# A change to a kernel

A Trainium2 kernel in raw Bass. Each change is traced through the code before it is run; then its result is given, and at the end why.

## The inputs

The reference program's inputs, by name, type and shape:

~~~text
x: float32 [16, 64, 128]
ctx_1024: float32 [16, 64, 128]
mask_BxS2_ik0: int32 [16, 64]
L0_xattn_w_q: float32 [128, 128]
L0_xattn_w_kv: float32 [128, 256]
L0_xattn_w_proj: float32 [128, 128]
L0_xattn_b_proj: float32 [128]
L0_xattn_g_x: float32 [128]
L0_xattn_b_x: float32 [128]
L0_xattn_g_kv: float32 [128]
L0_xattn_b_kv: float32 [128]
L0_ffn_Wq: float32 [16, 128, 64]
L0_ffn_Wk: float32 [16, 128, 64]
L0_ffn_Wv: float32 [16, 8, 128, 64]
L0_ffn_Wo: float32 [16, 8, 64, 128]
L0_ffn_Wsel_v: float32 [16, 8, 128]
L0_ffn_Wsel_o: float32 [16, 8, 128]
L0_ffn_ln1_g: float32 [128]
L0_ffn_ln1_b: float32 [128]
L0_ffn_ln2_g: float32 [128]
L0_ffn_ln2_b: float32 [128]
L0_ffn_W1: float32 [128, 512]
L0_ffn_b1: float32 [512]
L0_ffn_W2: float32 [512, 128]
L0_ffn_b2: float32 [128]
~~~

## The kernel

This version passes the check below. Parts that the changes do not touch are left out, as marked.

~~~python
from contextlib import ExitStack
import numpy as np
import concourse.bass as bass
from concourse import mybir
F32 = mybir.dt.float32
F32R = mybir.dt.float32r
BF16 = mybir.dt.bfloat16
I32 = mybir.dt.int32
ALU = mybir.AluOpType
ACT = mybir.ActivationFunctionType
AX_X = mybir.AxisListType.X
P = 128
BATCH, SEQ, DIM = 16, 64, 128
TILES = BATCH * SEQ // P
XH, XD = 16, 8
H, HD, E = 16, 64, 8
HP = H // 2
# ... lines 18 to 24 left out
SPLITS = 3
# ... lines 26 to 28 left out
C_ID, C_BLK, C_COS, C_SIN, C_RANK, C_END = 0, 128, 132, 164, 196, 204
C_COLS, C_ROWS = C_END, C_END + 16
C_ALL = C_ROWS + 3 * DIM
def constants():
    c = np.zeros((P, C_END), np.float32)
    c[:, C_ID:C_ID + P] = np.eye(P)
    own = np.arange(P)[:, None] // XD % 4 == np.arange(4)[None]
    c[:, C_BLK:C_BLK + 4] = own * np.float32(XD ** -0.5)
    inv = 10000.0 ** (-np.arange(HALF_ROT, dtype=np.float32) / HALF_ROT)
    angle = (np.arange(P) % SEQ).astype(np.float32)[:, None] * inv[None].astype(np.float32)
# ... lines 39 to 42 left out
    row = np.arange(P)
    sel = np.zeros((P, 2, E, P), np.float32)
    for pair in range(2):
        for e in range(E):
            for half in range(2):
                rows = (row // 32 == 2 * pair + half) & (row % 32 < 8 * SPLITS) & (row % 8 == e)
                sel[rows, pair, e, half * HD:(half + 1) * HD] = 1
# ... lines 50 to 59 left out
    def __init__(self, sem, per, first=0):
        self.sem, self.per, self.first = sem, per, first
    def at(self, i, k=None):
        return i * self.per + (self.per if k is None else k) + self.first
class QuarterCount:
    def __init__(self, shared, last, per):
        self.shared, self.last, self.per = shared, last, per
    def of(self, n):
        return self.last if n == QUARTERS - 1 else self.shared
    def at(self, n, k=None):
        before = 0 if n == QUARTERS - 1 else n * self.per
        return self.of(n), before + (self.per if k is None else k)
class Room:
    def __init__(self, hat, nT, kT, v, qd, p, mx, att, rc, o, oT, X, X0, X1):
        self.hat, self.nT, self.kT, self.v, self.qd, self.p, self.mx = hat, nT, kT, v, qd, p, mx
        self.att, self.rc, self.o, self.oT, self.X, self.X0, self.X1 = att, rc, o, oT, X, X0, X1
def layout(inputs, const):
# ... lines 77 to 83 left out
    cols[:, 8:12] = ff["b1"].reshape(4, P).T
    rows = [np.broadcast_to(a["L0_" + n], (P, DIM)) for n in ("xattn_b_proj", "ffn_ln2_g", "ffn_ln2_b")]
    out = {
# ... lines 87 to 89 left out
        "Wv": ff["Wv"].transpose(2, 0, 1, 3).reshape(P, H, E * HD),
        "Wo": ff["Wo"].reshape(HP, 2, E, HD, DIM).transpose(1, 3, 0, 2, 4).reshape(P, H, E * HD),
        "Wsel": np.concatenate([ff[n].reshape(H * E, DIM).T for n in ("Wsel_v", "Wsel_o")], 1),
        "W1": ff["W1"], "W2": ff["W2"].reshape(4, P, DIM).transpose(1, 0, 2),
        "params": np.concatenate([const, cols] + rows, 1),
    }
    return {n: np.ascontiguousarray(t) for n, t in out.items()}
def build(nc, x, ctx_in, mask, w_x, Wq, Wk, Wv, Wo, Wsel, W1, W2, const_params, const_sel, const_fill, const_idb,
          out):
    st = ExitStack()
    with st:
        def sb(name, shape, dt=F32):
            return st.enter_context(nc.sbuf_tensor(name, shape, dt))
        def sem(name, per=1, first=0):
            return Count(st.enter_context(nc.semaphore(name)), per, first)
        def quarter_sem(name, per=1):
            shared, last = (st.enter_context(nc.semaphore(name + end)) for end in ("", "_last"))
            return QuarterCount(shared, last, per)
        params = sb("params", [P, C_ALL])
        cst = params[:, 0:C_END]
        ident = cst[:, C_ID:C_ID + P]
# ... lines 111 to 118 left out
        Wq_sb = sb("Wq_sb", [P, H, HD])
        Wk_sb = sb("Wk_sb", [P, H, HD])
# ... lines 121 to 125 left out
        rows = params[:, C_ROWS:C_ROWS + 3 * DIM].rearrange("p (a d) -> p a d", a=3)
# ... lines 127 to 134 left out
        oT_all = sb("oT_all", [P, HP, TILES * P])
# ... lines 136 to 145 left out
        x_v = sb("x_v", [P, XH, XD + 1])
        x_qd = sb("x_qd", [P, 2, 2, 2, SEQ])
        x_p = sb("x_p", [P, XH, SEQ])
        x_mx = sb("x_mx", [P, XH])
        x_att = sb("x_att", [P, XH, SEQ])
        late_w = sb("late_w", [P, 16, P])
        x_rc = sb("x_rc", [P, XH])
        x_o = sb("x_o", [P, XH, XD])
        x_oT = sb("x_oT", [P, P])
        f_bn = sb("f_bn", [P, 6])
        f_mv = sb("f_mv", [P, 2])
        f_ve = sb("f_ve", [P, 3])
        x2_s = sb("x2_s", [P, DIM])
        gate_next = sb("gate_next", [P, 2, H, E])
        srcT = sb("srcT", [P, 2, P])
        srcT_hi = sb("srcT_hi", [P, 2, P], F32R)
        srcT_lo = sb("srcT_lo", [P, 2, P], F32R)
        sg = sb("sg", [P, 2 * H, E])
        lg_e = sb("lg_e", [P, 2 * H, E])
        top = sb("top", [P, 2, 2 * H])
        eq = sb("eq", [P, 2 * H, E])
        oh1 = sb("oh1", [P, 2 * H, E])
        oh2 = sb("oh2", [P, 2 * H, E])
        l2 = lg_e
        kk = sb("kk", [P, 2 * H])
        gate = sb("gate", [P, 2, 2, H, E])
        go3 = sb("go3", [P, QUADS, 4, 4, E], BF16)
        go_n = sb("go_n", [P, H, E])
# ... lines 174 to 180 stand in the diff
        tail_mv = sb("tail_mv", [P, 2, QUARTERS, QT, 2])
        tail_ve = sb("tail_ve", [P, 2, QUARTERS, 2, QT])
        with ExitStack() as phase_1:
            def sb_1(name, shape, dt=F32):
                return phase_1.enter_context(nc.sbuf_tensor(name, shape, dt))
            wv_hi = sb_1("wv_hi", [P, H, E * HD], F32R)
            wv_lo = sb_1("wv_lo", [P, H, E * HD], F32R)
            qk = sb_1("qk", [P, 2 * H, HD])
            kT = sb_1("kT", [P, HP, P])
            p_f = sb_1("p_f", [P, H, SEQ])
        with ExitStack() as arrival:
            big_w = arrival.enter_context(nc.sbuf_tensor("big_w", [P, H, E * HD], F32))
        wo_lo = sb("wo_lo", [P, H, E * HD], F32R)
        wo_hi = sb("wo_hi", [P, H, E * HD], F32R)
        g_hi = sb("g_hi", [P, 4, HTOK], F32R)
# ... lines 196 to 202 stand in the diff
        W1_sb = late_w[:, 8:12, :].rearrange("p h s -> p (h s)")
        W2_sb = late_w[:, 12:16, :]
        ps = st.enter_context(nc.psum_tensor("ps", [P, 8, 512], F32))
        Y = [ps[:, 0, :], ps[:, 1, :]]
        A = ps[:, 2:4, :].rearrange("p a b -> p (a b)")
        T = ps[:, 4:6, :].rearrange("p a b -> p (a b)")
        X = ps[:, 6:8, :].rearrange("p a b -> p (a b)")
        X0, X1 = ps[:, 6, :], ps[:, 7, :]
        room = Room(hat=x_hat, nT=x_nT, kT=x_kT, v=x_v, qd=x_qd, p=x_p, mx=x_mx, att=x_att, rc=x_rc,
                    o=x_o, oT=x_oT, X=X, X0=X0, X1=X1)
        spare = qk[:].rearrange("p h n -> p (h n)")
        beside_room = Room(
            hat=spare[:, 0:2 * P].rearrange("p (a d) -> p a d", a=2),
# ... lines 216 to 222 stand in the diff
        go_quads = go_n[:].rearrange("p (q h) e -> p q h e", q=QUADS)
        def go_part(k):
# ... lines 225 to 233 stand in the diff
            return beside_room if isinstance(j, int) and j == 1 else room
        loads = {n: sem("ld_" + n) for n in
                 ["sel", "x", "ctx", "mask", "vec", "xw", "qk", "wsel", "ff", "idb"]}
        ld_wv = [sem(f"ld_wv{k}") for k in range(H // 2)]
        ld_wo = [sem(f"ld_wo{k}") for k in range(HP)]
        wv_rounded, wv_split, wv_split_dve = sem("wv_rounded"), sem("wv_split"), sem("wv_split_dve")
        set_dve, set_pool = sem("set_dve"), sem("set_pool")
        HEAD_TILES = 2
        xs_bn, xs_mv, xs_r, xs_hat = sem("xs_bn"), sem("xs_mv"), sem("xs_r", 9), sem("xs_hat", 2)
        xs_tp, xs_n, xs_proj = sem("xs_tp"), sem("xs_n", 2), sem("xs_proj")
        xs_qk, xs_sa, xs_s = sem("xs_qk", 3), sem("xs_sa"), sem("xs_s")
        xs_mx, xs_e, xs_pt = sem("xs_mx"), sem("xs_e"), sem("xs_pt")
        xs_att, xs_pv, xs_rc, xs_o = sem("xs_att"), sem("xs_pv"), sem("xs_rc"), sem("xs_o")
        xs_ot, xs_otc, xs_pj, xs_x2 = sem("xs_ot"), sem("xs_otc"), sem("xs_pj"), sem("xs_x2")
        xs_b, xs_keep = sem("xs_b"), sem("xs_keep")
        fs_bn, fs_mv, fs_r, fs_src = sem("fs_bn"), sem("fs_mv"), sem("fs_r", 4), sem("fs_src")
        g_tp, g_srcT, g_g, g_lg, g_top = sem("g_tp"), sem("g_srcT"), sem("g_g"), sem("g_lg"), sem("g_top", 11)
        g_one, g_sig, g_gate = sem("g_one"), sem("g_sig"), sem("g_gate", 2)
        f_srcT, f_gate, f_q, f_k, f_qkev = sem("f_srcT"), sem("f_gate"), sem("f_q"), sem("f_k"), sem("f_qkev", 2)
        f_low = sem("f_low")
        f_go, f_gt, f_got, f_rot = sem("f_go", 5), sem("f_gt"), sem("f_got"), sem("f_rot", 4)
# ... lines 255 to 262 stand in the diff
        ORDER = (0, 3, 4, 1, 5, 6, 2, 7)
        PER_PAIR = E - DIRECT
        SPLIT_STEPS = HP * PER_PAIR
        LATE = 2
        VEC_LOADS, FF_LOADS = 2, 2
        p_res, p_bc, p_gm, p_main = sem("p_res"), sem("p_bc", STEPS), sem("p_gm", STEPS), sem("p_main", STEPS)
        wo_rounded, wo_split, p_hi = sem("wo_rounded"), sem("wo_split"), sem("p_hi", SPLIT_STEPS)
        p_lo, p_low = sem("p_lo", SPLIT_STEPS), sem("p_low", SPLIT_STEPS)
        WO_PIECES = H // 2
        TAIL_SHIFT = 31
        AHEAD = 4
        def early_tails(s, at, tail):
            for n in range(2):
                if s - TAIL_SHIFT * n in at:
                    tail(n, at.index(s - TAIL_SHIFT * n))
        def late_tails(steps, tail):
            for k in range(steps):
                tail(QUARTERS - 2, k)
                tail(QUARTERS - 1, k)
        def direct(s):
            return ORDER[s % E] < DIRECT
        def splits(s):
            return sum(not direct(t) for t in range(s + 1))
        t_acc, t_rt, t_bn, t_mv = [quarter_sem(*a) for a in (("t_acc",), ("t_rt",), ("t_bn", QT), ("t_mv", QT))]
        t_r, t_z, t_zt, t_y1 = [quarter_sem(*a) for a in (("t_r", 2), ("t_z", QT), ("t_zt",), ("t_y1",))]
        t_h, t_relu, t_o = [quarter_sem(*a) for a in (("t_h", 4), ("t_relu", 4), ("t_o",))]
        t_z2, t_z2t, u_bn = [quarter_sem(*a) for a in (("t_z2",), ("t_z2t",), ("u_bn", QT))]
# ... lines 290 to 292 left out
        def first(i):
            return isinstance(i, int) and i == 0
# ... lines 295 to 300 left out
        acc = [ps[:, 0, :], ps[:, 5, :]]
        BC = [ps[:, 1, :], ps[:, 6, :], ps[:, 7, :]]
        def tail_banks(n):
            a, h0, h1 = (1, 6, 7) if n == QUARTERS - 1 else (4, 2, 3)
            return ps[:, a, 0:QTOK], [ps[:, h0, 0:QTOK], ps[:, h1, 0:QTOK]]
        def columns(n):
            return slice(n % 2 * QTOK, (n % 2 + 1) * QTOK)
        att_flat, qT_flat = att[:, :, :].rearrange("p h s -> p (h s)"), q_T[:].rearrange("p k s -> p (k s)")
# ... lines 309 to 311 left out
        z_t = x_p[:, 0:8, :].rearrange("p h s -> p (h s)")
        z2_t = x_qd[:].rearrange("p b a h s -> p (b a h s)").rearrange("p (t d) -> p t d", t=HT)
        @block.sync
        def _(sp):
# ... lines 316 to 332 left out
            for k in range(HP):
                sp.wait_ge(f_y.sem, f_y.at(TILES - 1, 2 * k + 2))
                sp.dma_start(big_w[:, 2 * k:2 * k + 2, :], Wo[:, 2 * k:2 * k + 2, :]).then_inc(ld_wo[k].sem, 16)
            for n in range(QUARTERS):
                sp.wait_ge(*u_out.at(n))
                tiles = slice(n * QT, (n + 1) * QT)
# ... lines 339 to 342 left out
        def _(pe):
            def x_transpose(j):
                r = at_room(j)
                pe.wait_ge(xs_hat.sem, xs_hat.at(j))
                pe.transpose(r.X0[:, 0:P], r.hat[:, 0, :], ident)
                pe.transpose(r.X0[:, P:2 * P], r.hat[:, 1, :], ident).then_inc(xs_tp.sem, 1)
# ... lines 349 to 355 left out
            def x_scores(j, half):
# ... lines 357 to 361 left out
                def eight_heads(g0, g1):
                    for k in range(4):
                        pair, b = k // 2, k % 2
                        for g in (g0, g1):
                            at = SEQ * (2 * (2 * g + pair) + b)
                            mm = pe.matmul(r.X[:, at:at + SEQ],
                                           r.qd[32 * g:32 * g + 32, b, pair].rearrange("p h s -> p (h s)"),
                                           r.kT[32 * g:32 * g + 32, SEQ * b:SEQ * b + SEQ], start=False,
                                           stop=(g % 2 == 1 and k == 3), skip_group_check=True)
                    return mm
                if half == 0:
# ... lines 373 to 381 left out
            def x_ptrans(j):
                r = at_room(j)
                pe.wait_ge(xs_e.sem, xs_e.at(j))
                for k in range(8):
                    mm = pe.transpose(r.X[:, P * k:P * k + P], r.p[:, 2 * k:2 * k + 2, :].rearrange(
                        "p h s -> p (h s)"), ident)
                mm.then_inc(xs_pt.sem, 1)
            def x_values(j, half):
                r = at_room(j)
                if half == 0:
                    pe.wait_ge(xs_att.sem, xs_att.at(j))
                for k in range(XH // 2 * half, XH // 2 * (half + 1)):
                    for b in range(2):
                        h = (k + XH // 2 * b) % XH
                        rows = slice(SEQ * b, SEQ * b + SEQ)
                        mm = pe.matmul(x_o_bank(r, h)[rows, (XD + 1) * (h % 8):(XD + 1) * (h % 8 + 1)],
                                       r.att[rows, h, :], r.v[rows, h, :], start=True, stop=True)
                if half == 1:
                    mm.then_inc(xs_pv.sem, 1)
            def x_otrans(j):
                r = at_room(j)
                pe.wait_ge(xs_o.sem, xs_o.at(j))
                pe.transpose(r.X1[:, 0:P], r.o[:, :, :].rearrange("p h d -> p (h d)"), ident).then_inc(xs_ot.sem, 1)
# ... lines 405 to 408 left out
            def g_transpose(g):
                pe.wait_ge(fs_src.sem, fs_src.at(g))
                pe.transpose(X1[:, 3 * P:4 * P], src_all[:, g, :], ident).then_inc(g_tp.sem, 1)
# ... lines 412 to 414 left out
            def f_project(i, half):
                w, dst, done = ((Wq_sb, T, f_q), (Wk_sb, A, f_k))[half]
                pe.wait_ge(g_srcT.sem, g_srcT.at(i))
                if i > 0 and half == 0:
                    pe.wait_ge(f_att.sem, f_att.at(i, 0))
                if i > 0 and half == 1:
                    pe.wait_ge(f_e.sem, f_e.at(i, 0))
                for c in range(2):
                    mm = pe.matmul(dst[:, 512 * c:512 * c + 512], srcT[:, i % 2],
                                   w[:, 8 * c:8 * c + 8, :].rearrange("p h s -> p (h s)"), start=True, stop=True)
                mm.then_inc(done.sem, 1)
            def f_value(i, h):
                if h < 2 and not first(i):
                    pe.wait_ge(f_vg.sem, f_vg.at(i, h - 1))
                if h >= 2:
                    pe.wait_ge(f_vg.sem, f_vg.at(i, h - 1))
                if h == 0:
                    pe.wait_ge(f_low.sem, f_low.at(i))
                    if first(i):
                        pe.wait_ge(xs_x2.sem, xs_x2.at(1))
                        pe.wait_ge(wv_split.sem, 3)
                        pe.wait_ge(wv_split_dve.sem, 5)
                hi, lo = srcT_hi[:, i % 2], srcT_lo[:, i % 2]
                pe.matmul(Y[h % 2], hi, wv_hi[:, h, :], start=True, stop=False)
                pe.matmul(Y[h % 2], hi, wv_lo[:, h, :], start=False, stop=False)
                pe.matmul(Y[h % 2], lo, wv_hi[:, h, :], start=False, stop=True).then_inc(f_y.sem, 1)
            def f_turn(i, half, dst, done):
                added = (f_raq, f_rak)[half]
                pe.wait_ge(added.sem, added.at(i))
                for k in range(8):
                    mm = pe.transpose(dst[:, P * k:P * k + P],
                                      qk[:, H * half + 2 * k:H * half + 2 * k + 2, :].rearrange(
                                          "p h s -> p (h s)"), ident)
# ... lines 448 to 454 stand in the diff
                if not first(i):
                    pe.wait_ge(f_otev.sem, f_otev.at(i, 0))
                f_turn(i, 1, T, f_kt)
            def f_scores(i, half):
                if half == 0:
                    pe.wait_ge(f_qb.sem, f_qb.at(i))
                    pe.wait_ge(f_kb.sem, f_kb.at(i))
                for n in range(HP * half, HP * (half + 1)):
                    for a in range(2):
                        k, b = (n + HP * a) % H // 2, n % 2
                        rows, at = slice(HD * a, HD * a + HD), SEQ * (2 * k + b)
                        mm = pe.matmul(A[rows, at:at + SEQ], q_T[rows, k, SEQ * b:SEQ * b + SEQ],
                                       kT[rows, k, SEQ * b:SEQ * b + SEQ], start=True, stop=True)
                if half == 1:
                    mm.then_inc(f_s.sem, 1)
            def f_ptrans(i):
                pe.wait_ge(f_e.sem, f_e.at(i))
                if i > 0:
                    pe.wait_ge(f_got.sem, f_got.at(i - 1))
                for k in range(8):
                    mm = pe.transpose(T[:, P * k:P * k + P], p_f[:, 2 * k:2 * k + 2, :].rearrange(
                        "p h s -> p (h s)"), ident)
                mm.then_inc(f_pt.sem, 1)
            def d_gtrans(i):
                pe.wait_ge(f_go.sem, f_go.at(i))
# ... lines 480 to 486 stand in the diff
                mm.then_inc(f_gt.sem, 1)
            def d_values(i, half):
                if half == 0:
                    pe.wait_ge(f_att.sem, f_att.at(i))
# ... lines 491 to 511 stand in the diff
                if i > 0:
                    f_project(i, 0)
                    f_project(i, 1)
                if x is not None:
                    x_transpose(x)
                f_value(i, 2)
                f_value(i, 3)
                if x is not None:
                    x_project(x)
                if g is not None:
                    g_transpose(g)
# ... lines 523 to 528 stand in the diff
                f_value(i, 5)
                if x is not None:
# ... lines 531 to 538 stand in the diff
                f_value(i, 8)
                f_value(i, 9)
                f_scores(i, 0)
                f_scores(i, 1)
                f_value(i, 10)
                f_value(i, 11)
                if d is not None:
                    d_gtrans(d)
                if x is not None:
                    x_ptrans(x)
                f_value(i, 12)
                f_value(i, 13)
                if x is not None:
                    x_values(x, 0)
                    x_values(x, 1)
                f_value(i, 14)
                if x is not None:
                    x_otrans(x)
                f_value(i, 15)
                f_ptrans(i)
                if x is not None:
                    x_out(x)
            pe.wait_ge(loads["vec"].sem, 16 * VEC_LOADS)
            pe.wait_ge(loads["xw"].sem, 16)
            x_transpose(0)
            x_transpose(1)
            x_project(0)
            x_project(1)
# ... lines 567 to 616 left out
            def experts(hf, beside):
                pe.wait_ge(p_res.sem, p_res.at(hf))
                for t in range(HT):
                    pe.matmul(acc[hf][:, P * t:P * t + P], z2_t[:, t, :], ident, start=(t == 0), stop=False,
# ... lines 621 to 634 left out
            def turn_back(src, ready, n, done):
                pe.wait_ge(*ready.at(n))
                for t in range(QT):
                    mm = pe.transpose(tail_banks(n)[0][:, P * t:P * t + P], src[:, P * t:P * t + P], ident)
                mm.then_inc(done.of(n), 1)
# ... lines 640 to 645 left out
            def tail_last(n):
                turn_back(z2T[:, columns(n)], t_z2, n, t_z2t)
            def tail_hidden(n, k):
                if k == 0:
                    pe.wait_ge(*t_y1.at(n))
                if k >= 2:
                    pe.wait_ge(*t_relu.at(n, k - 1))
                pe.matmul(tail_banks(n)[1][k % 2], W1_sb[:, P * k:P * k + P], y1T[:, columns(n)], start=True,
                          stop=True).then_inc(t_h.of(n), 1)
            def tail_second(n, k):
                pe.wait_ge(*t_relu.at(n, k + 1))
                mm = pe.matmul(tail_banks(n)[0], W2_sb[:, k, :], hT[k][:, columns(n)], start=(k == 0), stop=(k == 3))
                if k == 3:
                    mm.then_inc(t_o.of(n), 1)
            def tail(n, k):
                if k == 0:
                    tail_rows(n)
                elif k == 1:
                    tail_columns(n)
                elif k < 6:
                    tail_hidden(n, k - 2)
                elif k < 10:
                    tail_second(n, k - 6)
                else:
                    tail_last(n)
            def first_half(s):
                if s == 0:
# ... lines 673 to 680 stand in the diff
            pe.wait_ge(f_got.sem, f_got.at(last - 1))
            pe.wait_ge(loads["sel"].sem, 16)
            experts(0, first_half)
            pe.wait_ge(loads["ff"].sem, 16 * FF_LOADS)
            pe.wait_ge(f_otev.sem, f_otev.at(last))
            pe.wait_ge(f_got.sem, f_got.at(last))
            experts(1, lambda s: early_tails(s, (1, 7, 14, 15, 16, 17, 18, 19, 20, 21, 24), tail))
            late_tails(11, tail)
        @block.scalar
        def _(act):
            def x_norm(j):
                r = at_room(j)
                act.wait_ge(xs_tp.sem, xs_tp.at(j))
                act.activation(r.nT[:, 0, :], r.X0[:, 0:P], ACT.Identity, bias=COL["b_x"],
                               scale=COL["g_x"]).then_inc(xs_n.sem, 1)
                act.activation(r.nT[:, 1, :], r.X0[:, P:2 * P], ACT.Identity, bias=COL["b_kv"],
                               scale=COL["g_kv"]).then_inc(xs_n.sem, 1)
            def x_exp(j):
                r = at_room(j)
                act.wait_ge(xs_mx.sem, xs_mx.at(j))
                for h in range(XH):
                    e = act.activation(r.p[:, h, :], r.X[:, SEQ * h:SEQ * h + SEQ], ACT.Exp, bias=r.mx[:, h:h + 1])
                e.then_inc(xs_e.sem, 1)
            def x_keep(j):
                act.wait_ge(xs_x2.sem, xs_x2.at(j))
                act.activation(x2_all[:, j, :], x2_s[:], ACT.Copy).then_inc(xs_keep.sem, 1)
            def x_center(j):
# ... lines 708 to 711 left out
                for k, t in ((0, x_all), (1, c_all)):
                    act.activation(r.hat[:, k, :], t[:, j, :], ACT.Identity, bias=x_nb[:, k, j:j + 1],
                                   scale=x_r[:, k, j:j + 1]).then_inc(xs_hat.sem, 1)
            def x_src(j):
                act.wait_ge(fs_r.sem, fs_r.at(j))
                act.activation(src_all[:, j, :], x2_s[:], ACT.Identity, bias=f_ve[:, 2:3],
                               scale=f_ve[:, 1:2]).then_inc(fs_src.sem, 1)
            def x_att_copy(j):
                r = at_room(j)
                act.wait_ge(xs_pt.sem, xs_pt.at(j))
                act.activation(r.att[:].rearrange("p h s -> p (h s)"), r.X, ACT.Copy).then_inc(xs_att.sem, 1)
            def x_ot_copy(j):
                r = at_room(j)
                act.wait_ge(xs_ot.sem, xs_ot.at(j))
                act.activation(r.oT[:], r.X1[:, 0:P], ACT.Copy).then_inc(xs_otc.sem, 1)
            def g_src(g):
# ... lines 728 to 730 left out
                act.activation(srcT[:, g % 2], X1[:, 3 * P:4 * P], ACT.Copy).then_inc(g_srcT.sem, 1)
            def g_src_hi(g):
                act.wait_ge(g_srcT.sem, g_srcT.at(g))
                act.activation(srcT_hi[:, g % 2], srcT[:, g % 2], ACT.Copy).then_inc(f_srcT.sem, 1)
            def g_logit(g):
                act.wait_ge(g_g.sem, g_g.at(g))
                act.activation(lg_e[:].rearrange("p h e -> p (h e)"), X1[:, P:3 * P], ACT.Exp,
                               scale=-1.0).then_inc(g_lg.sem, 1)
            def g_plus_one(g):
                act.wait_ge(g_lg.sem, g_lg.at(g))
                act.activation(lg_e[:], lg_e[:], ACT.Copy, bias=1.0).then_inc(g_one.sem, 1)
            def f_take_gates(i):
                act.wait_ge(g_gate.sem, g_gate.at(i))
                if not first(i):
                    act.wait_ge(f_vg.sem, f_vg.at(i, 0))
                if i >= 2:
                    act.wait_ge(f_go.sem, f_go.at(i - 2))
                act.activation(gate[:, i % 2], gate_next[:], ACT.Copy).then_inc(f_gate.sem, 1)
            def f_q_out(i):
                act.wait_ge(f_q.sem, f_q.at(i))
                act.activation(qk[:, 0:H, NROT:HD], proj(0)[:, :, NROT:HD], ACT.Copy).then_inc(f_qkev.sem, 1)
            def f_k_out(i):
                act.wait_ge(f_k.sem, f_k.at(i))
                act.activation(qk[:, H:2 * H, NROT:HD], proj(1)[:, :, NROT:HD], ACT.Copy).then_inc(f_qkev.sem, 1)
            def f_q_copy(i):
                act.wait_ge(f_qt.sem, f_qt.at(i))
                act.activation(q_T[:].rearrange("p k s -> p (k s)"), A, ACT.Copy,
                               scale=float(HD) ** -0.5).then_inc(f_qb.sem, 1)
            def f_k_copy(i):
                act.wait_ge(f_kt.sem, f_kt.at(i))
                act.activation(kT[:].rearrange("p k s -> p (k s)"), T, ACT.Copy).then_inc(f_kb.sem, 1)
# ... lines 762 to 778 stand in the diff
                    act.wait_ge(f_gt.sem, f_gt.at(i, 0))
                act.activation(go_part(0), go_quads, ACT.Copy).then_inc(f_go.sem, 1)
            def d_go_mid(i):
                act.wait_ge(f_go.sem, f_go.at(i, 3))
                act.activation(go_part(1), go_quads, ACT.Copy).then_inc(f_go.sem, 1)
            def d_gt_copy(i):
                act.wait_ge(f_gt.sem, f_gt.at(i))
# ... lines 786 to 792 stand in the diff
                act.wait_ge(ld_wo[k].sem, 16)
                act.activation(wo_part[0][:, k, DIRECT:E, :], wo_now[:, k, DIRECT:E, :], ACT.Copy).then_inc(
                    wo_rounded.sem, 1)
            def tile(i, d, g, x):
                if g is not None and i > 0:
                    x_keep(g)
                if i > 0:
                    f_q_out(i)
                    f_k_out(i)
                if x is not None:
                    x_norm(x)
                if x is not None and x + 1 < TILES:
                    x_center(x + 1)
                if i == TILES - 1:
                    round_wo(0)
                if g is not None and i > 0:
                    x_src(g)
                if g is not None:
                    g_src(g)
                    g_logit(g)
# ... lines 813 to 826 stand in the diff
                    x_exp(x)
                if d is not None:
                    d_gt_copy(d)
                if x is not None:
                    x_att_copy(x)
                f_exps(i)
                if x is not None:
                    x_ot_copy(x)
                f_att_copy(i)
                if g is not None:
                    f_take_gates(g)
            act.wait_ge(set_pool.sem, 1)
            act.activation(warm_up[:], powers[:, 0:1], ACT.Exp)
            act.wait_ge(loads["vec"].sem, 16 * VEC_LOADS)
            def round_wv(lo, hi):
                for k in range(lo, hi):
                    act.wait_ge(ld_wv[k].sem, 16)
                    act.activation(wv_hi[:, 2 * k:2 * k + 2, :], wv_raw[:, 2 * k:2 * k + 2, :],
                                   ACT.Copy).then_inc(wv_rounded.sem, 1)
            x_center(0)
            x_center(1)
            x_norm(0)
            x_norm(1)
            x_exp(0)
            x_att_copy(0)
            round_wv(0, 2)
            x_exp(1)
# ... lines 854 to 875 left out
            tile(TILES - 1, TILES - 2, None, None)
            round_wo(2)
            round_wo(3)
            def experts(hf, beside):
                for s in range(STEPS):
                    if not direct(s):
                        q = splits(s) - 1
                        act.wait_ge(p_gm.sem, p_gm.at(hf, s + 1))
                        if hf == 1 or q >= 4:
                            act.wait_ge(p_low.sem, p_low.at(hf, q - 3))
                        act.activation(g_hi[:, q % 4, :], g_ring[s % RING], ACT.Copy).then_inc(p_hi.sem, 1)
                    beside(s)
            def tail_take(n):
                act.wait_ge(p_low.sem, p_low.at(n // 2))
                act.activation(r1T[:, columns(n)], acc[n // 2][:, columns(n)], ACT.Copy).then_inc(t_acc.of(n), 1)
            def tail_gain(n):
                act.wait_ge(*t_zt.at(n))
                act.activation(y1T[:, columns(n)], tail_banks(n)[0], ACT.Identity, bias=COL["ln1_b"],
                               scale=COL["ln1_g"]).then_inc(t_y1.of(n), 1)
            def tail_relu(n, k):
                act.wait_ge(*t_h.at(n, k + 1))
                act.activation(hT[k][:, columns(n)], tail_banks(n)[1][k % 2], ACT.Relu,
                               bias=b1_sb[:, k:k + 1]).then_inc(t_relu.of(n), 1)
            def tail(n, k):
                if k == 0:
                    tail_gain(n)
                else:
# ... lines 903 to 915 stand in the diff
                    round_wo(4 + (8, 16, 21, 28).index(s))
            experts(0, first_half)
            act.wait_ge(loads["ff"].sem, 16 * FF_LOADS)
            tail_take(0)
            tail_take(1)
            experts(1, lambda s: early_tails(s, (13, 16, 17, 18, 19), tail))
            tail_take(2)
            tail_take(3)
            late_tails(5, tail)
        @block.vector
        def _(dve):
            def x_stats(lo, hi):
                for j in range(lo, hi):
                    dve.bn_stats(x_bn[:, 0, j, :], x_all[:, j, :]).then_inc(xs_bn.sem, 1)
                    dve.bn_stats(x_bn[:, 1, j, :], c_all[:, j, :]).then_inc(xs_bn.sem, 1)
                dve.wait_ge(xs_bn.sem, 2 * hi)
                for j in range(lo, hi):
                    for k in range(2):
                        dve.bn_aggr(x_mv[:, k, j, :], x_bn[:, k, j, :]).then_inc(xs_mv.sem, 1)
            def x_bias(j):
                if not first(j):
                    dve.wait_ge(fs_src.sem, fs_src.at(j, 0))
                    dve.wait_ge(xs_keep.sem, xs_keep.at(j, 0))
                dve.tensor_tensor(x2_s[:], x_all[:, j, :], rows[:, 0, :], ALU.add).then_inc(xs_b.sem, 1)
            def x_blocks(j):
                r = at_room(j)
                dve.wait_ge(xs_proj.sem, xs_proj.at(j))
                q = r.X0[:, 2 * P:3 * P].rearrange("p (b o s) -> p b o s", b=2, o=1)
                dve.tensor_tensor(r.qd[:].rearrange("p b a h s -> p b (a h) s"), q.broadcast_to([P, 2, 4, SEQ]),
                                  head_block.rearrange("p (o h q) -> p o h q", o=1, q=1).broadcast_to([P, 2, 4, SEQ]),
                                  ALU.mult).then_inc(xs_qk.sem, 1)
                dve.tensor_tensor(r.kT[:], r.X0[:, 3 * P:4 * P], keep_k[:, j, :], ALU.mult).then_inc(xs_qk.sem, 1)
                dve.tensor_scalar(r.v[:, :, 0:XD], r.X0[:, 0:P].rearrange("p (h d) -> p h d", d=XD), 1.0, None,
                                  ALU.mult).then_inc(xs_qk.sem, 1)
            def x_soft(j):
# ... lines 951 to 953 left out
                dve.tensor_reduce(r.mx[:], s, AX_X, ALU.max, negate=True).then_inc(xs_mx.sem, 1)
            def x_divide(j):
                r = at_room(j)
                dve.wait_ge(xs_pv.sem, xs_pv.at(j))
                o = r.X.rearrange("p (a n) -> p a n", a=2)[:, :, 0:8 * (XD + 1)].rearrange("p a (h d) -> p a h d", h=8)
                rc = r.rc[:].rearrange("p (a h) -> p a h", a=2)
                dve.reciprocal(rc, o[:, :, :, XD]).then_inc(xs_rc.sem, 1)
                dve.wait_ge(xs_rc.sem, xs_rc.at(j))
                dve.tensor_tensor(r.o[:].rearrange("p (a h) d -> p a h d", a=2), o[:, :, :, 0:XD],
                                  rc.unsqueeze(3).broadcast_to([P, 2, 8, XD]), ALU.mult).then_inc(xs_o.sem, 1)
# ... lines 964 to 978 left out
            def g_top2(g, start, end):
                rank = rank_t.unsqueeze(1).broadcast_to([P, 2 * H, E])
                def at(step):
                    turn = start <= step < end
                    if turn and step >= 3:
                        dve.wait_ge(g_top.sem, g_top.at(g, step - 2))
                    return turn
                if at(1):
                    dve.wait_ge(g_one.sem, g_one.at(g))
                    dve.reciprocal(sg[:], lg_e[:]).then_inc(g_sig.sem, 1)
# ... lines 989 to 1003 left out
                                                 op1=ALU.add).then_inc(g_top.sem, 1)
                    if k == 0 and at(8):
                        dve.tensor_reduce(top[:, 1, :], l2[:], AX_X, ALU.max).then_inc(g_top.sem, 1)
            def f_rope(i, half):
                a = slice(H * half, H * half + H)
                part = proj(half)[:, :, 0:NROT]
                dve.wait_ge(f_qkev.sem, f_qkev.at(i, half + 1))
                dve.tensor_tensor(rot_s[:, a, :], part, sin_t.unsqueeze(1).broadcast_to([P, H, NROT]),
                                  ALU.mult).then_inc(f_rot.sem, 1)
                dve.tensor_tensor((part, rot_ck)[half], part, cos_t.unsqueeze(1).broadcast_to([P, H, NROT]),
                                  ALU.mult).then_inc(f_rot.sem, 1)
            def f_rot_q(i):
                h, part = HALF_ROT, proj(0)[:, :, 0:NROT]
                dve.wait_ge(f_rot.sem, f_rot.at(i, 2))
                dve.tensor_tensor(qk[:, 0:H, 0:h], part[:, :, 0:h], rot_s[:, 0:H, h:2 * h], ALU.add).then_inc(f_raq.sem, 1)
                dve.tensor_tensor(qk[:, 0:H, h:2 * h], part[:, :, h:2 * h], rot_s[:, 0:H, 0:h],
                                  ALU.add).then_inc(f_raq.sem, 1)
            def f_gate_value(i, h):
                if h == 0:
                    dve.wait_ge(f_gate.sem, f_gate.at(i))
                dve.wait_ge(f_y.sem, f_y.at(i, h + 1))
                if h % 2 == 0 and (h >= 4 or not first(i)):
                    dve.wait_ge(f_es.sem, f_es.at(i, 3 * (h // 2 - 1)))
                dve.tensor_tensor(gy[:, h % 4], Y[h % 2].rearrange("p (e n) -> p e n", e=E),
                                  gate[:, i % 2, 0, h, :].unsqueeze(2).broadcast_to([P, E, HD]),
                                  ALU.mult).then_inc(f_vg.sem, 1)
            def f_soft(i):
                dve.wait_ge(f_s.sem, f_s.at(i))
# ... lines 1032 to 1042 stand in the diff
            def d_go_rest(i):
                dve.wait_ge(f_go.sem, f_go.at(i, 2))
                dve.tensor_tensor(go_quads, go_quads, go_part(0), ALU.subtract).then_inc(f_go.sem, 1)
            def d_go_low(i):
                dve.wait_ge(f_go.sem, f_go.at(i, 4))
                dve.tensor_tensor(go_part(2), go_quads, go_part(1), ALU.subtract).then_inc(f_go.sem, 1)
            def tile(i, d, g, x):
                if g is not None and i > 0:
                    x_end(g)
                f_gate_value(i, 0)
                f_gate_value(i, 1)
                f_rope(i, 0)
                f_rot_q(i)
                f_rope(i, 1)
                f_gate_value(i, 2)
                if g is not None:
                    g_top2(g, 0, 1)
                f_gate_value(i, 3)
                if x is not None:
                    x_blocks(x)
                if d is not None:
                    d_divide(d)
                f_gate_value(i, 4)
                f_gate_value(i, 5)
                if d is not None:
                    d_go_rest(d)
                if g is not None:
# ... lines 1070 to 1167 left out
            def tail_gain(n):
                dve.wait_ge(*u_mv.at(n))
                for t in range(QT):
                    dve.scalar_tensor_tensor(out=z_t[:, columns(n)][:, P * t:P * t + P],
                                             in0=tail_banks(n)[0][:, P * t:P * t + P],
                                             scalar=tail_mv[:, 1, n, t, 0:1], in1=rows[:, 1, :], op0=ALU.subtract,
# ... lines 1174 to 1181 left out
            def tail_bias():
                dve.wait_ge(loads["ff"].sem, 16 * FF_LOADS)
                dve.tensor_tensor(x2_all[:], x2_all[:], rows[:, 2, :].unsqueeze(1).broadcast_to([P, TILES, DIM]),
# ... lines 1185 to 1233 left out
        def _(pool):
            def x_rstd(n, lo, hi):
                t = slice(lo, hi)
# ... lines 1237 to 1269 left out
            def f_rot_k(i):
                h, a = HALF_ROT, slice(H, 2 * H)
                pool.wait_ge(f_rot.sem, f_rot.at(i))
# ... lines 1273 to 1275 left out
            def f_expert_sum(i, pair):
# ... lines 1277 to 1282 left out
                if pair == 0 and not first(i):
                    pool.wait_ge(f_pv.sem, f_pv.at(i, 0))
                pool.tensor_tensor(v[:, 2 * pair:2 * pair + 2, 0:HD], g[:, :, 0, :], g[:, :, 1, :],
# ... lines 1286 to 1352 left out
def kernel(**inputs):
# ... lines 1354 to 1366 left out
    args.append(nc.dram_tensor("out_0", (BATCH, SEQ, DIM), F32, kind="ExternalOutput").ap())
# ... lines 1368 to 1370 left out
~~~

## The check

Each version is built for the chip and then run in the instruction-level simulator with its race detector on. The run must end, and the outputs must be finite and agree with the reference within bounds. A version can fail by a data race, a semaphore race, a deadlock, NaN or inf, wrong values, a read of memory that it has not written, or a refusal by the build. The simulator fills memory that was never written with NaN and refuses most reads of bytes that still belong to an earlier tile.

## Change 1, to the kernel above

~~~diff
--- before.py
+++ after.py
@@ -174,7 +174,8 @@
         q_T = sb("q_T", [P, HP, P])
         f_mx = sb("f_mx", [P, H])
         att = sb("att", [P, H, SEQ])
-        v = sb("v", [P, H, HD + 1])
+        v = sb("v", [P, H, HD])
+        f_sum = sb("f_sum", [P, H])
         gy = sb("gy", [P, 4, E, HD])
         f_rc = sb("f_rc", [P, H])
         tail_bn = sb("tail_bn", [P, 2, QUARTERS, QT, 6])
@@ -196,7 +197,6 @@
         g_lo = sb("g_lo", [P, 4, HTOK], F32R)
         rot_s = kT[:].rearrange("p k t -> p (k t)").rearrange("p (h n) -> p h n", n=NROT)
         rot_ck = p_f[:, 0:8, :].rearrange("p h s -> p (h s)").rearrange("p (h n) -> p h n", n=NROT)
-        o_sb = x_p
         gy_flat = gy[:].rearrange("p k e n -> p (k e n)")
         mask_k = gy_flat[:, 0:TILES * P].bitcast(I32).rearrange("p (t s) -> p t s", t=TILES)
         sel = late_w[:, 0:8, :].rearrange("p h s -> p (h s)").bitcast(BF16).rearrange("p (a m) -> p a m", m=P)
@@ -216,7 +216,7 @@
             nT=spare[:, 2 * P:4 * P].rearrange("p (a d) -> p a d", a=2),
             kT=spare[:, 4 * P:5 * P], oT=kT[:, 0, :], o=kT[:, 1, :].rearrange("p (h d) -> p h d", d=XD),
             qd=spare[:, 8 * P:12 * P].rearrange("p (b a h s) -> p b a h s", b=2, a=2, h=2),
-            v=v[:, :, HD - XD:HD + 1], p=p_f, mx=f_mx, att=att, rc=f_rc,
+            v=v[:, :, HD - XD - 1:HD], p=p_f, mx=f_mx, att=att, rc=f_rc,
             X=ps[:, 0:2, :].rearrange("p a b -> p (a b)"), X0=ps[:, 0, :], X1=ps[:, 1, :])
         def x_o_bank(r, h):
             return (r.X0, r.X1)[h // 8]
@@ -225,9 +225,8 @@
             return go3[:, :, :, k, :]
         def proj(half):
             return (T, A)[half].rearrange("p (h n) -> p h n", h=H)
-        def o_banks():
-            return (ps[:, 2:4, 0:7 * (HD + 1)].rearrange("p a (h d) -> p a h d", h=7),
-                    ps[:, 4, 0:2 * (HD + 1)].rearrange("p (h d) -> p h d", h=2))
+        def sum_bank(a):
+            return ps[:, 2 + a, 0:HP]
         def gt_bank(i):
             return ps[:, 2 if i == TILES - 1 else 4, 0:2 * P].bitcast(BF16)
         def at_room(j):
@@ -255,8 +254,8 @@
         f_raq, f_rak = sem("f_raq", 2), sem("f_rak", 2)
         f_qt, f_kt, f_qb, f_kb = sem("f_qt"), sem("f_kt"), sem("f_qb"), sem("f_kb")
         f_s, f_m, f_e = sem("f_s"), sem("f_m"), sem("f_e")
-        f_pt, f_att, f_pv, f_rcs = sem("f_pt"), sem("f_att"), sem("f_pv"), sem("f_rcs", 2)
-        f_on, f_ot, f_otev = sem("f_on", 2), sem("f_ot"), sem("f_otev")
+        f_pt, f_att, f_pv, f_rcs = sem("f_pt"), sem("f_att"), sem("f_pv"), sem("f_rcs")
+        f_sm, f_otev = sem("f_sm"), sem("f_otev")
         f_y, f_vg, f_es = sem("f_y", H), sem("f_vg", H), sem("f_es", 3 * H // 2)
         STEPS = HP * E
         DIRECT = 3
@@ -448,7 +447,6 @@
                 mm.then_inc(done.sem, 1)
             def f_qtrans(i):
                 if not first(i):
-                    pe.wait_ge(f_on.sem, f_on.at(i, 0))
                     pe.wait_ge(f_rcs.sem, f_rcs.at(i, 0))
                 f_turn(i, 0, A, f_qt)
             def f_ktrans(i):
@@ -480,7 +478,7 @@
                 if i < TILES - 1:
                     pe.wait_ge(f_kb.sem, f_kb.at(i + 1))
                 if i == TILES - 1:
-                    pe.wait_ge(f_on.sem, f_on.at(i))
+                    pe.wait_ge(f_rcs.sem, f_rcs.at(i))
                 for q in range(QUADS):
                     mm = pe.transpose(gt_bank(i)[:, P * q:P * q + P], go3[:, q].rearrange("p h s e -> p (h s e)"),
                                       identb[:])
@@ -491,21 +489,25 @@
                     pe.wait_ge(f_es.sem, f_es.at(i))
                     if not (isinstance(i, int) and i == TILES - 1):
                         pe.wait_ge(f_raq.sem, f_raq.at(i + 1))
-                        pe.wait_ge(f_rot.sem, f_rot.at(i + 1))
                 for n in range(H // 2 * half, H // 2 * (half + 1)):
                     for b in range(2):
                         h, rows = (n + H // 2 * b) % H, slice(SEQ * b, SEQ * b + SEQ)
-                        mm = pe.matmul(ps[rows, 2 + h // 7, (HD + 1) * (h % 7):(HD + 1) * (h % 7 + 1)],
-                                       att[rows, h, :], v[rows, h, :], start=True, stop=True)
+                        to = slice(HD * (h % 2), HD * (h % 2) + HD)
+                        mm = pe.matmul(T[to, P * (h // 2) + SEQ * b:P * (h // 2) + SEQ * b + SEQ],
+                                       v[rows, h, :], att[rows, h, :], start=True, stop=True)
                 if half == 1:
                     mm.then_inc(f_pv.sem, 1)
-            def d_otrans(i):
-                pe.wait_ge(f_on.sem, f_on.at(i))
-                pe.wait_ge(f_rcs.sem, f_rcs.at(i))
-                for k in range(HP):
-                    mm = pe.transpose(T[:, P * k:P * k + P],
-                                      o_sb[:, 2 * k:2 * k + 2, :].rearrange("p h s -> p (h s)"), ident)
-                mm.then_inc(f_ot.sem, 1)
+            def d_sums(i):
+                pe.wait_ge(f_e.sem, f_e.at(i))
+                if not (isinstance(i, int) and i == TILES - 1):
+                    pe.wait_ge(f_rot.sem, f_rot.at(i + 1))
+                by_batch = f_sum[:, :].rearrange("p (k b) -> p b k", b=2)
+                for a in range(2):
+                    own = slice(HD * a, HD * a + HD)
+                    for b in range(2):
+                        mm = pe.matmul(sum_bank(a)[SEQ * b:SEQ * b + SEQ, :], ident[own, own], by_batch[own, b, :],
+                                       start=True, stop=True)
+                mm.then_inc(f_sm.sem, 1)
             def tile(i, d, g, x):
                 f_value(i, 0)
                 f_value(i, 1)
@@ -523,6 +525,7 @@
                 if d is not None:
                     d_values(d, 0)
                     d_values(d, 1)
+                    d_sums(d)
                 if g is not None:
                     g_logits(g)
                 f_value(i, 4)
@@ -531,8 +534,6 @@
                     x_scores(x, 0)
                     x_scores(x, 1)
                 f_qtrans(i)
-                if d is not None:
-                    d_otrans(d)
                 f_value(i, 6)
                 f_value(i, 7)
                 f_ktrans(i)
@@ -673,8 +674,7 @@
                     d_values(last, 0)
                 if s == 1:
                     d_values(last, 1)
-                if s == 7:
-                    d_otrans(last)
+                    d_sums(last)
                 if s == 12:
                     d_gtrans(last)
             last = TILES - 1
@@ -762,17 +762,12 @@
             def f_exps(i):
                 act.wait_ge(f_m.sem, f_m.at(i))
                 for h in range(H):
-                    e = act.activation(p_f[:, h, :], A[:, SEQ * h:SEQ * h + SEQ], ACT.Exp, bias=f_mx[:, h:h + 1], accum_out=f_rc[:, h:h + 1])
+                    e = act.activation(p_f[:, h, :], A[:, SEQ * h:SEQ * h + SEQ], ACT.Exp, bias=f_mx[:, h:h + 1],
+                                       accum_out=f_sum[:, h:h + 1])
                 e.then_inc(f_e.sem, 1)
             def f_att_copy(i):
                 act.wait_ge(f_pt.sem, f_pt.at(i))
                 act.activation(att[:].rearrange("p h s -> p (h s)"), T, ACT.Copy).then_inc(f_att.sem, 1)
-            def d_o_out(i):
-                act.wait_ge(f_rcs.sem, f_rcs.at(i))
-                wide_o, last_o = o_banks()
-                act.activation(o_sb[:, 0:14, :].rearrange("p (a h) d -> p a h d", a=2), wide_o[:, :, :, 0:HD],
-                               ACT.Copy).then_inc(f_on.sem, 1)
-                act.activation(o_sb[:, 14:16, :], last_o[:, :, 0:HD], ACT.Copy).then_inc(f_on.sem, 1)
             def d_go_hi(i):
                 act.wait_ge(f_go.sem, f_go.at(i, 1))
                 if i > 0:
@@ -786,7 +781,7 @@
                 act.activation(goT_all[:, :, P * i:P * i + P], gt_bank(i).rearrange("p (q t) -> p q t", q=QUADS),
                                ACT.Copy).then_inc(f_got.sem, 1)
             def d_ot_copy(i):
-                act.wait_ge(f_ot.sem, f_ot.at(i))
+                act.wait_ge(f_pv.sem, f_pv.at(i))
                 act.activation(oT_all[:, :, bass.ds(i * P, P)], T.rearrange("p (h t) -> p h t", h=HP),
                                ACT.Copy).then_inc(f_otev.sem, 1)
             def round_wo(k):
@@ -813,14 +808,12 @@
                     g_plus_one(g)
                 if d is not None:
                     d_go_hi(d)
-                    d_o_out(d)
+                    d_ot_copy(d)
                     d_go_mid(d)
                 if g is not None:
                     g_src_hi(g)
                 if i == TILES - 1:
                     round_wo(1)
-                if d is not None:
-                    d_ot_copy(d)
                 f_q_copy(i)
                 f_k_copy(i)
                 if x is not None:
@@ -903,13 +896,11 @@
                     tail_relu(n, k - 1)
             def first_half(s):
                 if s == 2:
-                    d_o_out(TILES - 1)
+                    d_ot_copy(TILES - 1)
                 if s == 5:
                     d_go_hi(TILES - 1)
                 if s == 8:
                     d_go_mid(TILES - 1)
-                if s == 11:
-                    d_ot_copy(TILES - 1)
                 if s == 15:
                     d_gt_copy(TILES - 1)
                 if s in (8, 16, 21, 28):
@@ -1032,11 +1023,8 @@
                 s = A.rearrange("p (h s) -> p h s", h=H)
                 dve.tensor_reduce(f_mx[:], s, AX_X, ALU.max, negate=True).then_inc(f_m.sem, 1)
             def d_divide(i):
-                dve.wait_ge(f_pv.sem, f_pv.at(i))
-                wide_o, last_o = o_banks()
-                dve.reciprocal(f_rc[:, 0:14].rearrange("p (a h) -> p a h", a=2),
-                               wide_o[:, :, :, HD]).then_inc(f_rcs.sem, 1)
-                dve.reciprocal(f_rc[:, 14:16], last_o[:, :, HD]).then_inc(f_rcs.sem, 1)
+                dve.wait_ge(f_sm.sem, f_sm.at(i))
+                dve.reciprocal(f_rc[:].rearrange("p (k a) -> p a k", a=2), ps[:, 2:4, 0:HP]).then_inc(f_rcs.sem, 1)
                 dve.wait_ge(f_rcs.sem, f_rcs.at(i))
                 dve.tensor_tensor(go_n[:], gate[:, i % 2, 1], f_rc[:].unsqueeze(2).broadcast_to([P, H, E]),
                                   ALU.mult).then_inc(f_go.sem, 1)
~~~

### Trace

1. Hunks in order.
 - `v` goes from [P,16,65] to [P,16,64]; `f_sum` [P,16] is new; the alias `o_sb = x_p` goes.
 - `beside_room.v` becomes `v[:, :, 55:64]`.
 - `o_banks` goes; `sum_bank(a)` is bank 2+a, columns 0:8.
 - `f_rcs` drops from 2 per tile to 1; `f_on` and `f_ot` go; `f_sm` is new.
 - `f_qtrans` and the last `d_gtrans` replace or drop `f_on` waits, keeping `f_rcs`.
 - `d_values` writes T (banks 4, 5) with operands swapped, and its `f_rot` wait goes.
 - `d_otrans` goes; `d_sums` comes, called after `d_values` in `tile` and at s=1 in `first_half`.
 - `f_exps` sends `accum_out` to `f_sum`; `d_o_out` goes; `d_ot_copy` waits on `f_pv` and moves earlier (s=2 at the end).
 - `d_divide` becomes one reciprocal of `ps[:, 2:4, 0:HP]`.

2. Layout of the sums. `f_scores` writes `A[rows, at:at+SEQ]` with rows 64a and at = 64(2k+b). The Exp at slot h=2k+b therefore puts in `f_sum[64a+q, 2k+b]` the sum for head 2k+a, batch b, query q. `by_batch[own, b, :]` selects rows 64a.. and columns b, b+2, ..., b+14, which is [64,8]. `ident[own, own]` is a 64x64 identity, so `sum_bank(a)[64b+q, k]` is the sum of head 2k+a. The reciprocal maps (a,k) to `f_rc` column 2k+a. Example: a=1, b=0, k=3 takes `f_sum[64+q, 6]` to `ps[q, 3, 3]`, then to `f_rc[q, 7]`. Head 7, token q is correct.

3. Layout of the values. `f_ptrans` turns p_f[64a+q, (b, key)] into `att[64b+key, 2k+a, q]`. `v[rows, h, :]` is stationary [64 keys, 64 dims] and att is moving [64 keys, 64 queries]. The output is `T[64a+d, 128k+64b+q]`. The old transpose of `o_sb[64b+q, (2k+a, d)]` gave the same address. Head 15, b=1 lands at rows 64:128, columns 960:1024, the end of bank 5. Each output has 64 columns inside one bank.

4. Does the missing ones column change the denominator? The printed chain from p_f to att is transpose and copy only, so the sum over keys of the same exponentials is the accumulator result. The skill page on activation tables says the accumulator output adds the fp32 results along the free dimension. `f_sum` is full after 16 Exps and `e.then_inc(f_e.sem, 1)` sits on the last one of a strict FIFO engine. Each column is written before `d_sums` reads it behind `f_e.at(i)`.

5. Are T's earlier readers done before `d_values(i-1)` in tile i? T holds the q projection of tile i. Readers are `f_q_out(i)`, `f_rope(i,0)` and `f_rot_q(i)`. `f_rope(i,0)` waits on the first `f_qkev`, and `f_rot_q` increments `f_raq` twice after waiting for two `f_rot` counts. The kept wait `f_raq.at(i+1)`, in d's index, covers both banks. For d=7, `f_att.at(7)` covers the last copy from T.

6. Are A's readers done before `d_sums`? A holds the k projection. `f_rope(i,1)` waits for both `f_qkev` counts, so `f_k_out` is included, and its two results bring `f_rot` to 4(i+1). `d_sums` waits for exactly that. For d=7, `f_e.at(7)` = 8 implies the Exps, and through `f_m` the max, are done with A.

7. Who overwrites next? `f_qtrans(i)` writes A after `f_rcs.at(i,0)` = i: for i=1 one increment, from `d_divide(0)`. With per=1 and a single reciprocal the count agrees. `f_ktrans(i)` writes T after `f_otev.at(i,0)`, which the copy from T raises. The dropped `f_on` guarded reads of old banks by `d_o_out`, which no longer exists. The removed `f_rot` wait reappears in `d_sums`, ahead of `f_qtrans` on the same queue.

8. `f_sum` overwritten too early? `f_exps(i)` waits `f_m(i)`, which follows `f_s(i)` from a matmul issued after `d_sums(i-1)`; the tensor-engine page says matmuls complete in program order. `f_rc`: the next reciprocal follows `d_go_rest` waiting for `f_go.at(i,2)`, hence after the multiply that read it.

9. PE row tiles in one bank. In `d_values`, b=0 uses h=n and b=1 uses h=n+8, so n=3 writes banks 4 and 5. At the turn, n=7,b=1 writes head 15 (bank 5, rows 64:128) and n=8,b=0 writes head 8 (bank 5, rows 0:64). These are different quadrants, which the PSUM page reports clean for two engines. The next same-quadrant pair, head 15 and head 9, has two matmuls between. Could they overlap on silicon? The printed lines do not settle that timing; `x_scores` places different row tiles on the same partitions of X as well. This stays a small risk. `d_sums` gives each row tile its own bank.

10. The end phase. At s=0 and s=1 the PE issues values and sums for tile 7. `experts(0)` uses banks 0, 1, 6, 7, disjoint from 2 to 5. `d_gtrans(7)` writes bank 2 after `f_rcs.at(7)` = 8. `experts(1)` accumulates in bank 5 after `f_otev.at(7)` = 8. Tail banks 2, 3, 4 follow the `f_rcs`, `f_got` and `f_otev` waits on the PE.

11. Cycles? In `tile`, ACT issues `f_q_out` and `f_k_out` first, DVE then ropes, PE runs values and sums, DVE divides, and ACT's `d_go_hi` gets f_go. `d_ot_copy` needs only `f_pv`, already issued. `d_go_mid` needs `d_go_rest`, which waits for `d_go_hi`. PE at `f_ktrans` needs `d_ot_copy`, which is behind nothing PE issues later. No loop closes. In `first_half` the ACT wait at s=2 needs PE's s=1.

12. The ones column of `beside_room`. `x_blocks(1)` writes columns 55:63, and x_divide reads the product with column 63. Its filling, formerly column 64, is in lines left out, with no hunk there. Those lines fit if they go through whole tensors or room views, and the printed part cannot settle it. Later overwriting by `f_expert_sum(0)` depends on `f_y`, whose first value waits `xs_x2.at(1)`; that closes the overlap.

13. Space and legality. `v` loses 64 bytes per partition and `f_sum` adds 64. The reciprocal has one PSUM input. Operands start at partitions 0 or 64 with K=M=64, fp32 into PSUM. x_p loses an aliased user, which only removes hazards.

14. Weighing: no certain fault appears. The riskiest new access is `d_sums` into banks 2 and 3 while the next k projection was there; `pe.wait_ge(f_rot.sem, f_rot.at(i + 1))` closes it. The residue is the unseen fill of column 63 and the half-turn in bank 5. The forecast is a pass.

Verdict before the run: it passes the check (chance of passing: 84 in 100).

### Result

The version failed with a data race.

~~~text
PsumBankConflict: PSUM bank conflict (core 0): PE WRITE(ps) and the earlier PE WRITE(ps) both use PSUM bank 5, partitions 0-31, and nothing orders them: the earlier instruction is PE instruction #343 and engine PE is only synchronized with PE instructions through #319. PSUM collision: two Tensor Engine matmuls from different row tiles (stationary operands at SBUF partitions 64 and 0, tiling mode 64x64) write the same PSUM bank quadrant (partitions 0-63 and 0-63) without ordering. The PE array runs different row tiles of one tiling mode concurrently; on trn2 this is NRT error 1004 (PSUM_COLLISION) at 4 or more fp32 columns per matmul and silently wrong sums at 1-2 columns.
Prior Instruction I-518 :  PE Matmult out=[dt.float32@ps_set+3008:[[4096, 64], [1, 64]]] in=[dt.float32@att_set+66432:[[1024, 64], [1, 64]], dt.float32@v_set+66432:[[1024, 64], [1, 64]]] start_tensor_calc=True stop_tensor_calc=True tile_size=(64, 64) tile_position=(64, 0) 
Current Instruction I-521 :  PE Matmult out=[dt.float32@ps_set+2560:[[4096, 64], [1, 64]]] in=[dt.float32@att_set+512:[[1024, 64], [1, 64]], dt.float32@v_set+512:[[1024, 64], [1, 64]]] start_tensor_calc=True stop_tensor_calc=True tile_size=(64, 64) tile_position=(0, 0) 
~~~

## Trying a fix

Step 9 found this turn: I-518 is head 14, b=1 (ps 3008, row tile 64), and I-521 is head 8, b=0 (ps 2560, row tile 0), both on bank 5, partitions 0-63. The new T output sets it off. The repair tried here orders `half == 1` behind `half == 0`.

~~~diff
--- before.py
+++ after.py
@@ -256,5 +256,5 @@
         f_s, f_m, f_e = sem("f_s"), sem("f_m"), sem("f_e")
         f_pt, f_att, f_pv, f_rcs = sem("f_pt"), sem("f_att"), sem("f_pv"), sem("f_rcs")
-        f_sm, f_otev = sem("f_sm"), sem("f_otev")
+        f_sm, f_otev, f_vh = sem("f_sm"), sem("f_otev"), sem("f_vh")
         f_y, f_vg, f_es = sem("f_y", H), sem("f_vg", H), sem("f_es", 3 * H // 2)
         STEPS = HP * E
@@ -490,4 +490,6 @@
                     if not (isinstance(i, int) and i == TILES - 1):
                         pe.wait_ge(f_raq.sem, f_raq.at(i + 1))
+                if half == 1:
+                    pe.wait_ge(f_vh.sem, f_vh.at(i))
                 for n in range(H // 2 * half, H // 2 * (half + 1)):
                     for b in range(2):
@@ -498,4 +500,6 @@
                 if half == 1:
                     mm.then_inc(f_pv.sem, 1)
+                else:
+                    mm.then_inc(f_vh.sem, 1)
             def d_sums(i):
                 pe.wait_ge(f_e.sem, f_e.at(i))
~~~

Within either half each bank takes one row tile, so the wait on head 15's completion separates all crossings in banks 4 and 5. The count is one per tile, raised earlier on the same queue, so no deadlock. `f_vh` takes one semaphore where `f_on` and `f_ot` went and `f_sm` came. The risk left is a fault hidden behind this one, likeliest the unseen fill of column 63; a pass is expected. Chance of passing: 87 in 100.

The patched version passed the check.

The pass confirms the wait on `f_vh` between the halves, and that no second fault was hidden in this check; the patched version was not run on a chip. It cures the fault. A single wait covers both banks, so head 8 also waits for heads 7 and 15, which write other quadrants, and the halves no longer overlap. The swapped operands and `d_sums` stay. The printed lines show no second place to mend.

## Why change 1 failed

The deciding rule is in the Trainium skill's PSUM page: different row tiles must not access one bank at the same time, and software has to order them. PE program order is not enough. The quoted rule speaks of a bank; the page's measured collision and the message above are for one quadrant of one bank.

Before the change `ps[rows, ...]` took the same `rows` as the operands, so in `d_values` each row tile kept its own output partitions.

A chip is exposed too: these outputs have 64 columns. Overlap of this exact pair on a chip was not run.

The trace in hindsight. Step 9 saw the turn but judged it wrongly. It called "head 15 and head 9" "The next same-quadrant pair". The order around the turn is 14, 7, 15, 8, 0, 9, so head 14 and head 8, both on partitions 0:64 of bank 5, come first.

It then asked whether two intervening matmuls separate the pair, and left that as "a small risk". Nothing waits there in the failing version, and the four matmuls 14, 7, 15, 8 occupy four distinct 64x64 array tiles, so none of them holds back the next by sharing a tile. The rule on row tiles decides the case, but the step cited only the two-engine measurement.

Its appeal to `x_scores` proves nothing without the left-out order of its group pairs.

Step 14 carried the error on: its "no certain fault appears" is false, and it ranked `d_sums` as the riskiest access. The fill of column 63 that step 12 doubted lies in lines that the patched version leaves alone, and it passed.

To carry over. When swapping matmul operands makes output partitions depend on something other than the contraction rows, list row tile, bank and quadrant for each matmul in issue order, and wherever a bank quadrant changes row tile within one tiling mode, check that a semaphore wait or an explicit drain, new or already there, puts the later matmul behind the earlier one's completion.
